# A change to a kernel

A Trainium2 kernel in Tile for eight cores. Each change is traced through the code before it is run; then its result is given, and at the end why.

## The reference

~~~python
import numpy as np
import jax
import jax.numpy as jnp
def _softmax(x, axis=-1):
    return jax.nn.softmax(x, axis=axis)
def _gelu(x):
    return jax.nn.gelu(x, approximate=True)
def _silu(x):
    return jax.nn.silu(x)
def _sigmoid(x):
    return jax.nn.sigmoid(x)
def _layernorm(x, axis=-1, eps=1e-05):
    m = jnp.mean(x, axis=axis, keepdims=True)
    v = jnp.var(x, axis=axis, keepdims=True)
    return (x - m) / jnp.sqrt(v + eps)
def _scatter_add(tgt, idx, src, axis=0):
    return tgt.at[idx].add(src)
def _segment_sum(src, seg, n):
    return jax.ops.segment_sum(src, seg, n)
kernel_name = 'mk_seq_postln_d1_jaxref_r4_96a1fb'
def setup_float32(seed: int=0):
    np.random.seed(seed)
    _w = jnp.asarray
    def _L0_attn_setup():
        import jax, jax.numpy as jnp
        import numpy as np
        B, T, D, H = (4, 512, 256, 16)
        HD = D // H
        NEG = -np.finfo(np.float32).max
        key = jax.random.key(0)
        ks = jax.random.split(key, 9)
        s = 1.0 / np.sqrt(D)
        return {'x': jax.random.normal(ks[0], (B, T, D), jnp.float32), 'wq': jax.random.normal(ks[1], (D, D), jnp.float32) * s, 'bq': jax.random.normal(ks[2], (D,), jnp.float32) * 0.02, 'wk': jax.random.normal(ks[3], (D, D), jnp.float32) * s, 'bk': jax.random.normal(ks[4], (D,), jnp.float32) * 0.02, 'wv': jax.random.normal(ks[5], (D, D), jnp.float32) * s, 'bv': jax.random.normal(ks[6], (D,), jnp.float32) * 0.02, 'wo': jax.random.normal(ks[7], (D, D), jnp.float32) * s, 'bo': jax.random.normal(ks[8], (D,), jnp.float32) * 0.02}
    _L0_attn_in = _L0_attn_setup()
    def _L0_ffn_setup():
        import jax, jax.numpy as jnp
        import numpy as np
        D_MODEL = 256
        D_FF = 1024
        NUM_EXPERTS = 8
        B, N = (16, 256)
        key = jax.random.key(0)
        ks = jax.random.split(key, 7)
        s_in = 1.0 / np.sqrt(D_MODEL)
        s_ff = 1.0 / np.sqrt(D_FF)
        return {'x': jax.random.normal(ks[0], (B, N, D_MODEL), dtype=jnp.float32), 'Wr': jax.random.uniform(ks[1], (D_MODEL, NUM_EXPERTS), jnp.float32, -s_in, s_in), 'br': jax.random.uniform(ks[2], (NUM_EXPERTS,), jnp.float32, -s_in, s_in), 'W1': jax.random.uniform(ks[3], (NUM_EXPERTS, D_MODEL, D_FF), jnp.float32, -s_in, s_in), 'b1': jax.random.uniform(ks[4], (NUM_EXPERTS, D_FF), jnp.float32, -s_in, s_in), 'W2': jax.random.uniform(ks[5], (NUM_EXPERTS, D_FF, D_MODEL), jnp.float32, -s_ff, s_ff), 'b2': jax.random.uniform(ks[6], (NUM_EXPERTS, D_MODEL), jnp.float32, -s_ff, s_ff)}
    _L0_ffn_in = _L0_ffn_setup()
    _d = {'L0_attn_x': _L0_attn_in['x'], 'L0_attn_wq': _L0_attn_in['wq'], 'L0_attn_bq': _L0_attn_in['bq'], 'L0_attn_wk': _L0_attn_in['wk'], 'L0_attn_bk': _L0_attn_in['bk'], 'L0_attn_wv': _L0_attn_in['wv'], 'L0_attn_bv': _L0_attn_in['bv'], 'L0_attn_wo': _L0_attn_in['wo'], 'L0_attn_bo': _L0_attn_in['bo'], 'L0_ffn_Wr': _L0_ffn_in['Wr'], 'L0_ffn_br': _L0_ffn_in['br'], 'L0_ffn_W1': _L0_ffn_in['W1'], 'L0_ffn_b1': _L0_ffn_in['b1'], 'L0_ffn_W2': _L0_ffn_in['W2'], 'L0_ffn_b2': _L0_ffn_in['b2']}
    _x0 = _d['L0_attn_x']
    _d['L0_attn_x'] = jax.random.normal(jax.random.fold_in(jax.random.key(0), 1), (4, 1024, 256), dtype=_x0.dtype)
    del _x0
    return _d
def reference_float32(L0_attn_x, L0_attn_wq, L0_attn_bq, L0_attn_wk, L0_attn_bk, L0_attn_wv, L0_attn_bv, L0_attn_wo, L0_attn_bo, L0_ffn_Wr, L0_ffn_br, L0_ffn_W1, L0_ffn_b1, L0_ffn_W2, L0_ffn_b2):
    def _L0_attn_ref(x, wq, bq, wk, bk, wv, bv, wo, bo):
        import jax, jax.numpy as jnp
        import numpy as np
        B, T, D, H = (4, 512, 256, 16)
        HD = D // H
        NEG = -np.finfo(np.float32).max
        b, t, d = x.shape
        def proj(w, bias):
            y = x @ w + bias
            return y.reshape(b, t, H, HD).transpose(0, 2, 1, 3)
        q = proj(wq, bq)
        k = proj(wk, bk)
        v = proj(wv, bv)
        scale = 1.0 / np.sqrt(HD).astype(np.float32)
        scores = jnp.einsum('bhqd,bhkd->bhqk', q, k) * scale
        mask = jnp.triu(jnp.full((t, t), NEG, jnp.float32), k=1)
        attn = jax.nn.softmax(scores + mask, axis=-1)
        out = jnp.einsum('bhqk,bhkd->bhqd', attn, v)
        out = out.transpose(0, 2, 1, 3).reshape(b, t, d)
        return out @ wo + bo
    def _L0_ffn_ref(x, Wr, br, W1, b1, W2, b2):
        import jax, jax.numpy as jnp
        import numpy as np
        D_MODEL = 256
        D_FF = 1024
        NUM_EXPERTS = 8
        B, N = (16, 256)
        scores = jnp.einsum('bh,he->be', x.mean(axis=1), Wr) + br
        top1 = jnp.argmax(scores, axis=-1)
        w1 = W1[top1]
        c1 = b1[top1]
        w2 = W2[top1]
        c2 = b2[top1]
        h = jax.nn.relu(jnp.einsum('bnh,bhf->bnf', x, w1) + c1[:, None, :])
        out = jnp.einsum('bnf,bfh->bnh', h, w2) + c2[:, None, :]
        return out
    x = L0_attn_x
    x = _layernorm(x + _L0_attn_ref(x, L0_attn_wq, L0_attn_bq, L0_attn_wk, L0_attn_bk, L0_attn_wv, L0_attn_bv, L0_attn_wo, L0_attn_bo), axis=-1)
    x = _layernorm(x + _L0_ffn_ref(x, L0_ffn_Wr, L0_ffn_br, L0_ffn_W1, L0_ffn_b1, L0_ffn_W2, L0_ffn_b2), axis=-1)
    return x
_drawn_inputs = setup_float32
def setup_float32(seed=0):
    import zlib
    import numpy as np
    out = dict(_drawn_inputs(seed))
    spreads = {}
    factors = {'L0_attn_bq': 8.0,
     'L0_attn_bk': 64.0,
     'L0_attn_bo': 2.962,
     'L0_ffn_b1': 4.001,
     'L0_ffn_b2': 3.171,
     'L0_attn_bv': 2.737}
    for name, (base, spread) in spreads.items():
        noise = np.random.default_rng([zlib.crc32(name.encode()), seed]).standard_normal(out[name].shape)
        drawn = base * np.exp(spread * noise) if base else spread * noise
        out[name] = jnp.asarray(drawn.astype(out[name].dtype))
    for name, factor in factors.items():
        out[name] = (out[name] * factor).astype(out[name].dtype)
    return out
def setup_inputs():
    return {k: jnp.asarray(v).astype(jnp.bfloat16) for k, v in setup_float32(0).items()}
def reference(**inputs):
    out = reference_float32(**{k: v.astype(jnp.float32) for k, v in inputs.items()})
    return jax.tree.map(lambda v: v.astype(jnp.bfloat16), out)
~~~

## The kernel

This version passes the check below.

~~~python
import concourse.bass as bass
from concourse import mybir
from concourse.libnrt import get_dma_mask_from_physical, logical_to_physical_core_id, PhysicalAddress
from concourse.masks import make_identity
BF = mybir.dt.bfloat16
F32 = mybir.dt.float32
I32 = mybir.dt.int32
U32 = mybir.dt.uint32
ACT = mybir.ActivationFunctionType
ALU = mybir.AluOpType
ET = mybir.EngineType
EPS = 1e-5
GROUP = [list(range(8))]
def input_shard_spec():
    return {"L0_attn_x": (("core_a", "core_b"), None, None)}
def _route(arm, target):
    rp = logical_to_physical_core_id(target, arm.node_id_4)
    pa = PhysicalAddress.from_phys(rp, arm.node_id_4)
    return pa, get_dma_mask_from_physical(arm.pa.phys, rp)
def kernel(tc, ins, outs):
    nc = tc.nc
    out = outs[0]
    V, S, G, PE = nc.vector, nc.scalar, nc.gpsimd, nc.tensor
    x = ins["L0_attn_x"]
    with tc.sbuf_pool(name="sb", bufs=1) as sb, tc.sbuf_pool(name="wk", bufs=2) as wk, \
            tc.psum_pool(name="ps", bufs=1) as ps:
        xn = sb.tile([128, 8, 256], BF, name="xn")
        wq = sb.tile([128, 2, 256], BF, name="wq")
        wkk = sb.tile([128, 2, 256], BF, name="wkk")
        wv = sb.tile([128, 2, 256], BF, name="wv")
        wo = sb.tile([128, 2, 256], BF, name="wo")
        brow = sb.tile([6, 128], BF, name="brow")
        b1row = sb.tile([64, 128], BF, name="b1row")
        bo = sb.tile([1, 256], BF, name="bo")
        b2 = sb.tile([1, 8, 256], BF, name="b2")
        br = sb.tile([1, 8], BF, name="br")
        wr = sb.tile([128, 2, 8], BF, name="wr")
        xo = sb.tile([128, 4, 256], BF, name="xo")
        w1 = sb.tile([128, 8, 2, 1024], BF, name="w1")
        w2 = sb.tile([128, 8, 8, 256], BF, name="w2")
        xv = x[0].rearrange("(n p) d -> p n d", p=128)
        def wview(nm):
            return ins[nm].rearrange("(k p) f -> p k f", p=128)
        nc.sync.dma_start(out=xn[:, 0:2], in_=xv[:, 0:2])
        S.dma_start(out=wkk[:], in_=wview("L0_attn_wk"))
        S.dma_start(out=wq[:], in_=wview("L0_attn_wq"))
        for i, nm in enumerate(("L0_attn_bq", "L0_attn_bk", "L0_attn_bv")):
            G.dma_start(out=brow[2 * i:2 * i + 2, :], in_=ins[nm].rearrange("(m p) -> m p", p=128))
        nc.sync.dma_start(out=xn[:, 2:4], in_=xv[:, 2:4])
        nc.sync.dma_start(out=wv[:], in_=wview("L0_attn_wv"))
        for t in range(2, 4):
            nc.sync.dma_start(out=xn[:, 2 * t:2 * t + 2], in_=xv[:, 2 * t:2 * t + 2])
        par_sp = nc.sync.partition_id() % 2
        nc.sync.dma_start(out=wo[:], in_=wview("L0_attn_wo"))
        nc.sync.dma_start(
            out=xo[:].rearrange("p n (o d) -> p n o d", o=1),
            in_=x[0].rearrange("(n p two) d -> p n two d", p=128, two=2)[:, :, bass.ds(par_sp, 1), :])
        nc.sync.dma_start(out=bo[:], in_=ins["L0_attn_bo"].rearrange("(o f) -> o f", o=1))
        nc.sync.dma_start(out=wr[:], in_=ins["L0_ffn_Wr"].rearrange("(k p) f -> p k f", p=128))
        nc.sync.dma_start(out=br[:], in_=ins["L0_ffn_br"].rearrange("(o f) -> o f", o=1))
        nc.sync.dma_start(out=b2[:], in_=ins["L0_ffn_b2"].rearrange("(o e) f -> o e f", o=1))
        nc.sync.dma_start(out=b1row[:], in_=ins["L0_ffn_b1"].rearrange("e (f p) -> (e f) p", p=128))
        for e in range(8):
            nc.sync.dma_start(out=w1[:, e], in_=ins["L0_ffn_W1"][e].rearrange("(k p) f -> p k f", p=128))
            nc.sync.dma_start(out=w2[:, e], in_=ins["L0_ffn_W2"][e].rearrange("(k p) f -> p k f", p=128))
        ident = sb.tile([128, 128], BF, name="ident")
        V.memset(ident[:], 0.0)
        make_identity(nc, ident[:], nomemset=True)
        wz = sb.tile([128, 512], BF, name="wz")
        V.memset(wz[:], 0.0)
        warm = sb.tile([1, 1], F32, name="warm")
        V.memset(warm[:], 0.0)
        S.activation(warm[:], warm[:], ACT.Exp)
        qmask = sb.tile([128, 2], F32, name="qmask")
        V.memset(qmask[:], 1.0)
        for a in range(4):
            G.affine_select(out=qmask[32 * a:32 * a + 32, 0:1], in_=qmask[32 * a:32 * a + 32, 0:1], pattern=[[0, 1]],
                            compare_op=ALU.is_ge, fill=0.0, base=15, channel_multiplier=-1)
            G.affine_select(out=qmask[32 * a:32 * a + 32, 1:2], in_=qmask[32 * a:32 * a + 32, 1:2], pattern=[[0, 1]],
                            compare_op=ALU.is_ge, fill=0.0, base=-16, channel_multiplier=1)
        m2 = sb.tile([128, 2, 64], BF, name="m2")
        V.memset(m2[:], 1.0)
        for c in range(2):
            G.affine_select(out=m2[0:64, c], in_=m2[0:64, c], pattern=[[1, 64]], compare_op=ALU.is_ge, fill=0.0,
                            base=0, channel_multiplier=-1)
            G.affine_select(out=m2[64:128, c], in_=m2[64:128, c], pattern=[[1, 64]], compare_op=ALU.is_ge, fill=0.0,
                            base=-(1 - c), channel_multiplier=-1)
        par_g = G.partition_id() % 2
        mask = sb.tile([128, 2, 64], BF, name="mask")
        for r in range(2):
            G.tensor_copy(mask[:, r:r + 1, :], m2[:, bass.ds(par_g, 1), :])
        ones = sb.tile([128, 1], BF, name="ones")
        V.memset(ones[:], 1.0)
        onesr = sb.tile([1, 128], BF, name="onesr")
        V.memset(onesr[:], 1.0)
        epst = sb.tile([128, 1], F32, name="epst")
        V.memset(epst[:], EPS)
        NP = 4
        pbuf = []
        for i in range(NP):
            pb = sb.tile([128, 2, 2, 1024], BF, name=f"pb{i}")
            V.memset(pb[:, :, :, 0:64], 0.0)
            pbuf.append(pb)
        va = []
        for t in range(4):
            v_ = sb.tile([128, 2, 16, 17], BF, name=f"va{t}")
            V.memset(v_[:, :, :, 16:17], 1.0)
            va.append(v_)
        rc = sb.tile([1, 8], F32, name="rc")
        V.memset(rc[:], 0.0)
        ev_t = [sb.tile([128, 8, 256], BF, name=f"every{t}") for t in range(4)]
        wrf = sb.tile([128, 2, 8], F32, name="wrf")
        brh = sb.tile([1, 8], F32, name="brh")
        par_pe = PE.partition_id() % 2
        def mi(dt=F32):
            if dt == F32:
                return ps.tile([128, 512], F32, name="mi", tag="mi", bufs=1)
            return ps.tile([128, 1024], BF, name="mi", tag="mi", bufs=1)
        def sct():
            return ps.tile([128, 2, 512], F32, name="sc", tag="sc", bufs=3)
        def obank():
            return ps.tile([128, 512], F32, name="o", tag="o", bufs=1)
        bcol = sb.tile([128, 6], F32, name="bcol")
        xT = [sb.tile([128, 2, 2, 2, 64], BF, name=f"xT{t}") for t in range(4)]
        kT = [sb.tile([128, 2, 256], BF, name=f"kT{t}") for t in range(4)]
        qT = [sb.tile([128, 2, 2, 128], BF, name=f"qT{t}") for t in range(4)]
        def ch_x(t, p, split=False):
            for kt in range(2):
                for b in range(2):
                    c = (kt * 2 + b) * 128
                    PE.transpose(p[:, c:c + 128], xn[:, 2 * t + b, kt * 128:kt * 128 + 128], ident[:])
            for kt in range(2):
                src = p[:, kt * 256:kt * 256 + 256].rearrange("p (b i two) -> p b two i", b=2, two=2)
                if split and kt:
                    S.copy(xT[t][:, kt], src)
                else:
                    V.tensor_copy(xT[t][:, kt], src)
        def ch_q(t, p):
            for m in range(2):
                for kt in range(2):
                    PE.matmul(p[:, m * 128:m * 128 + 128], lhsT=wq[:, kt, m * 128:m * 128 + 128],
                              rhs=xT[t][:, kt, :, bass.ds(par_pe, 1), :].rearrange("p b o i -> p b (o i)"),
                              start=kt == 0, stop=kt == 1)
            for m in range(2):
                V.scalar_tensor_tensor(
                    qT[t][:, m], p[:, m * 128:m * 128 + 128].unsqueeze(1).to_broadcast([128, 2, 128]), bcol[:, m:m + 1],
                    qmask[:].unsqueeze(2).to_broadcast([128, 2, 128]), op0=ALU.add, op1=ALU.mult)
        def ch_k(t, p, act=False):
            for m in range(2):
                for kt in range(2):
                    PE.matmul(p[:, m * 256:m * 256 + 256], lhsT=wkk[:, kt, m * 128:m * 128 + 128],
                              rhs=xT[t][:, kt].rearrange("p b two i -> p (b two i)"), start=kt == 0, stop=kt == 1)
            if act:
                for m in range(2):
                    S.activation(kT[t][:, m], p[:, m * 256:m * 256 + 256], ACT.Identity, bias=bcol[:, 2 + m:3 + m])
            else:
                V.tensor_tensor(kT[t][:], p[:, 0:512].rearrange("p (m k) -> p m k", m=2),
                                bcol[:, 2:4].unsqueeze(2).to_broadcast([128, 2, 256]), op=ALU.add)
        def ch_v(t, p):
            for b in range(2):
                for kt in range(2):
                    PE.matmul(p[:, b * 256:b * 256 + 256], lhsT=xT[t][:, kt, b].rearrange("p two i -> p (two i)"),
                              rhs=wv[:, kt], start=kt == 0, stop=kt == 1)
            V.tensor_copy(va[t][:, :, :, 0:16], p[:, 0:512].rearrange("p (b h d) -> p b h d", b=2, h=16))
        def s_piece(dst, t, u, g, s, k):
            m, rg = u // 2, 2 * (u % 2) + g
            rows = slice(32 * rg, 32 * rg + 32)
            q = qT[t][rows, m, s, 64:128] if k == 2 * t + 1 else qT[t][rows, m, s, 0:128]
            PE.matmul(dst, lhsT=kT[k // 2][rows, m, (k % 2) * 128:(k % 2) * 128 + 128], rhs=q, start=True, stop=True,
                      tile_position=(32 * rg, 0))
        def units(t):
            d = [2 * t + 1, 2 * t]
            rest = list(range(2 * t))
            if t == 0:
                return [[(0, d), (1, d)]]
            if t == 1:
                return [[(s, d + rest)] for s in range(2)]
            if t == 2:
                return [[(0, d), (1, d)], [(0, rest)], [(1, rest)]]
            return [[(0, d + rest[:2])], [(0, rest[2:])], [(1, d + rest[:2])], [(1, rest[2:])]]
        def poff(t, k):
            return 64 if k == 2 * t + 1 else 128 if k == 2 * t else 256 + 128 * k
        def unit(t, u, pb, un):
            sp = sct()
            col = 0
            segs = []
            for s, blks in un:
                c0 = col
                for k in blks:
                    w = 64 if k == 2 * t + 1 else 128
                    for g in range(2):
                        s_piece(sp[:, g, col:col + w], t, u, g, s, k)
                    col += w
                segs.append((s, col - c0, poff(t, blks[0])))
            s, w, o = segs[0]
            n = len(segs)
            if n == 2:
                S.activation(pb[:, :, :, o:o + w], sp[:, :, 0:2 * w].rearrange("p g (s w) -> p g s w", s=2),
                             ACT.Exp, scale=0.25)
            else:
                S.activation(pb[:, :, s, o:o + w], sp[:, :, 0:w], ACT.Exp, scale=0.25)
            if un[0][1][0] == 2 * t + 1:
                tgt = pb[:, :, s:s + n, 64:192]
                V.tensor_tensor(tgt, tgt, mask[:].rearrange("p a b -> p (a b)").unsqueeze(1).unsqueeze(1)
                                .to_broadcast([128, 2, n, 128]), op=ALU.mult)
        def pv(t, u, s, pb, o):
            for g in range(2):
                h = 8 * (u // 2) + 2 * (2 * (u % 2) + g) + s
                blks = [2 * t + 1, 2 * t] + list(range(2 * t))
                for i, k in enumerate(blks):
                    off = 0 if k == 2 * t + 1 else poff(t, k)
                    PE.matmul(o[:, h, :], lhsT=pb[:, g, s, off:off + 128], rhs=va[k // 2][:, k % 2, h, :],
                              start=i == 0, stop=i == len(blks) - 1)
        bop = sb.tile([1, 256], BF, name="bop")
        bvb = sb.tile([128, 2], BF, name="bvb")
        x1 = [sb.tile([128, 256], BF, name=f"x1_{t}") for t in range(4)]
        x1T = sb.tile([128, 2, 512], BF, name="x1T")
        csum = sb.tile([128, 2, 4], F32, name="csum")
        b1T = sb.tile([128, 64], F32, name="b1T")
        def rstd_dve(var):
            nv = wk.tile([128, 1], F32, name="nv")
            V.tensor_scalar(nv[:], var, scalar1=EPS, scalar2=-0.5, op0=ALU.add, op1=ALU.mult)
            ve = wk.tile([128, 1], F32, name="ve")
            V.tensor_scalar(ve[:], var, scalar1=EPS, scalar2=None, op0=ALU.add)
            y = wk.tile([128, 1], F32, name="y")
            V.tensor_scalar(y[:].bitcast(I32), ve[:].bitcast(I32), scalar1=-0.5, scalar2=float(0x5f3759df),
                            op0=ALU.mult, op1=ALU.add)
            a = wk.tile([128, 1], F32, name="a")
            for _ in range(3):
                V.scalar_tensor_tensor(a[:], y[:], nv[:], y[:], op0=ALU.mult, op1=ALU.mult)
                V.scalar_tensor_tensor(y[:], a[:], 1.5, y[:], op0=ALU.add, op1=ALU.mult)
            return y
        def rstd_act(var):
            sd = wk.tile([128, 1], F32, name="sd")
            S.activation(sd[:], var, ACT.Sqrt, bias=epst[:])
            y = wk.tile([128, 1], F32, name="yy")
            V.reciprocal(y[:], sd[:])
            return y
        def stats(y_ps):
            st = wk.tile([128, 6], F32, name="st")
            V.bn_stats(out=st[:], in_=y_ps)
            mv = wk.tile([128, 2], F32, name="mv")
            V.bn_aggr(out=mv[:], in_=st[:])
            return mv
        def scale_shift(dst, src, mv, r):
            V.tensor_scalar(dst, src, scalar1=mv[:, 0:1], scalar2=r[:], op0=ALU.subtract, op1=ALU.mult)
        def p_bo():
            p = mi()
            for kt in range(2):
                PE.matmul(p[0:1, 0:256], lhsT=bvb[:, kt:kt + 1], rhs=wo[:, kt], start=kt == 0, stop=False)
            PE.matmul(p[0:1, 0:256], lhsT=ones[0:1, :], rhs=bo[:], start=False, stop=True)
            V.tensor_copy(bop[:], p[0:1, 0:256])
        def p_b1():
            p = mi(BF)
            PE.transpose(p[:, 0:64], b1row[:], ident[0:64, 0:64])
            V.tensor_copy(b1T[:], p[:, 0:64])
        at_ = {}
        def p_norm(t, o):
            rec = wk.tile([128, 16], F32, name="rec")
            V.reciprocal(rec[:], o[:, :, 16])
            at = wk.tile([128, 16, 16], BF, name="at")
            V.tensor_tensor(at[:], o[:, :, 0:16], rec[:].unsqueeze(2).to_broadcast([128, 16, 16]), op=ALU.mult)
            at_[t] = at
        def p_at(t):
            p = mi(BF)
            at = at_[t]
            for kt in range(2):
                PE.transpose(p[:, kt * 128:kt * 128 + 128], at[:, 8 * kt:8 * kt + 8, :].rearrange("p h d -> p (h d)"),
                             ident[:])
            aT = wk.tile([128, 2, 128], BF, name="aT")
            V.tensor_copy(aT[:].rearrange("p a b -> p (a b)"), p[:, 0:256])
            at_[t] = aT
        def p_y(t, last):
            y = mi()
            PE.matmul(y[:, 0:256], lhsT=ident[:], rhs=xo[:, t], start=True, stop=False)
            PE.matmul(y[:, 0:256], lhsT=onesr[:], rhs=bop[:], start=False, stop=False)
            for kt in range(2):
                PE.matmul(y[:, 0:256], lhsT=at_[t][:, kt], rhs=wo[:, kt], start=False, stop=kt == 1)
            if last:
                mv = stats(y[:, 0:256])
                scale_shift(x1[t][:], y[:, 0:256], mv, rstd_act(mv[:, 1:2]))
            else:
                ys = wk.tile([128, 256], F32, name="ys")
                V.tensor_copy(ys[:], y[:, 0:256])
                mv = stats(ys[:])
                scale_shift(x1[t][:], ys[:], mv, rstd_dve(mv[:, 1:2]))
        def p_c(t):
            p = mi()
            for kt in range(2):
                PE.matmul(p[:, kt:kt + 1], lhsT=x1[t][:, kt * 128:kt * 128 + 128], rhs=ones[:], start=True, stop=True)
            V.tensor_copy(csum[:, :, t], p[:, 0:2])
        def p_xt(t, last):
            p = mi(BF)
            for kt in range(2):
                PE.transpose(p[:, kt * 128:kt * 128 + 128], x1[t][:, kt * 128:kt * 128 + 128], ident[:])
            dst = x1T[:, :, t * 128:t * 128 + 128]
            src = p[:, 0:256].rearrange("p (a b) -> p a b", a=2)
            (S.copy if last else V.tensor_copy)(dst, src)
        def main(cc):
            cc.wait_entry_barrier(synchronizes=[rc[:]] + [e[:] for e in ev_t])
            with tc.manual_schedule(engines={ET.PE, ET.Activation}):
                attention()
            G.tensor_copy(wrf[:], wr[:])
            G.tensor_scalar(brh[:], br[:], scalar1=0.5, scalar2=None, op0=ALU.mult)
            router(cc)
        def attention():
            wo_ = obank()
            for _ in range(5):
                PE.matmul(wo_[:], lhsT=ident[:], rhs=wz[:], start=True, stop=True)
            A = sct()
            ch_x(0, A[:, 0].bitcast(BF), split=True)
            bp = A[:, 1].bitcast(BF)
            PE.transpose(bp[:, 0:6], brow[:], ident[0:6, 0:6])
            V.tensor_copy(bcol[:], bp[:, 0:6])
            B = sct()
            ch_q(0, B[:, 0])
            ch_k(0, B[:, 1], act=True)
            ch_x(1, mi(BF))
            C = sct()
            ch_v(0, C[:, 0])
            ob = obank()
            ch_k(1, ob)
            G.tensor_copy(bvb[:], bcol[:, 4:6])
            fill = [(0, lambda: ch_q(1, mi())), (1, lambda: ch_v(1, mi())), (2, p_bo)]
            for t, st in ((2, 4), (3, 12)):
                for j, f in enumerate((lambda p, t=t: ch_x(t, p), lambda p, t=t: ch_q(t, p), lambda p, t=t: ch_k(t, p),
                                       lambda p, t=t: ch_v(t, p))):
                    fill.append((st + j, (lambda f=f, j=j: f(mi(BF if j == 0 else F32)))))
            fill.append((26, p_b1))
            pvs = []
            n = q = 0
            for t in range(4):
                o = [None]
                for u in range(4):
                    pb = pbuf[q % NP]
                    q += 1
                    us = units(t)
                    for i, un in enumerate(us):
                        unit(t, u, pb, un)
                        ready = n + 3
                        if i == len(us) - 1 or (t == 3 and i == 1) or (t == 2 and i == 1):
                            both = t == 0
                            for s in ((0, 1) if both else (0,) if i != len(us) - 1 else (1,)):
                                pvs.append((ready, t, u, s, pb, o))
                        if t == 1 and i == 0:
                            pvs.append((ready, t, u, 0, pb, o))
                        fill.sort(key=lambda z: z[0])
                        if fill and fill[0][0] <= n:
                            fill.pop(0)[1]()
                        while pvs and pvs[0][0] <= n:
                            run_pv(pvs.pop(0), fill, n)
                        n += 1
            while fill:
                fill.pop(0)[1]()
            while pvs:
                run_pv(pvs.pop(0), None, n)
        def run_pv(item, fill, n):
            _, t, u, s, pb, o = item
            if o[0] is None:
                o[0] = obank()
            ov = o[0][:, 0:272].rearrange("p (h d) -> p h d", h=16)
            pv(t, u, s, pb, ov)
            if u == 3 and s == 1:
                if t == 3:
                    sq = sb.tile([1, 1], F32, name="sq")
                    S.activation(sq[:], pb[0:1, 0, 1, 1023:1024], ACT.Sqrt)
                p_norm(t, ov)
                if t < 3:
                    fill += [(n + 2, lambda: p_at(t)), (n + 3, lambda: p_y(t, False)), (n + 7, lambda: p_c(t)),
                             (n + 8, lambda: p_xt(t, False))]
                else:
                    p_at(3)
                    p_y(3, True)
                    p_c(3)
                    p_xt(3, True)
        def router(cc):
            rs = sb.tile([128, 2], F32, name="rs")
            V.tensor_reduce(rs[:], csum[:], axis=mybir.AxisListType.X, op=ALU.add)
            pr = obank()
            for kt in range(2):
                PE.matmul(pr[0:1, 0:8], lhsT=rs[:, kt:kt + 1], rhs=wrf[:, kt], start=kt == 0, stop=kt == 1)
            sc = sb.tile([1, 8], F32, name="scr")
            V.scalar_tensor_tensor(sc[:], pr[0:1, 0:8], 1.0 / 1024.0, brh[:], op0=ALU.mult, op1=ALU.add)
            wp = mi()
            for _ in range(10):
                PE.matmul(wp[:], lhsT=ident[:], rhs=x1T[:, 0], start=True, stop=True)
            for arm in tc.SwitchCoreId([ET.Pool], n=128):
                pa, _ = _route(arm, arm.logical ^ 1)
                cc.remote_dma(rc[:], sc[:], remote_sem=cc.sems[4], pid=pa.pnc, routing_id=pa.rid, dma_engine_mask=0x1)
            cc.wait_inc(cc.sems[4], 1, acquire=[rc[:]])
            tot = sb.tile([1, 8], F32, name="tot")
            V.tensor_add(tot[:], sc[:], rc[:])
            mx = sb.tile([1, 8], F32, name="mx")
            ix = sb.tile([1, 8], U32, name="ix")
            V.max(mx[:], tot[:])
            V.max_index(ix[:], mx[:], tot[:])
            ev = nc.values_load(ix[0:1, 0:1], engines=[ET.PE, ET.Activation, ET.DVE], min_val=0, max_val=7,
                                skip_runtime_bounds_check_because="max_index over eight scores is in 0..7")
            with tc.manual_schedule(engines={ET.PE, ET.Activation, ET.DVE}):
                ffn(cc, ev)
        def ffn(cc, ev):
            b1v = b1T[:].rearrange("p (e f) -> p e f", e=8)
            hT = [sb.tile([128, 512], BF, name=f"hT{f}") for f in range(8)]
            for f in range(8):
                if f % 2 == 0:
                    ph = sct()
                for kt in range(2):
                    PE.matmul(ph[:, f % 2], lhsT=w1[:, bass.ds(ev, 1), kt, f * 128:f * 128 + 128].rearrange("p o f -> p (o f)"),
                              rhs=x1T[:, kt], start=kt == 0, stop=kt == 1)
                if f % 2 == 0:
                    S.activation(hT[f][:], ph[:, f % 2], ACT.Relu, bias=b1v[:, bass.ds(ev, 1), f])
                else:
                    V.tensor_scalar(hT[f][:], ph[:, f % 2], scalar1=b1v[:, bass.ds(ev, 1), f], scalar2=0.0,
                                    op0=ALU.add, op1=ALU.max)
            ys = [mi()[:, 0:256], obank()[:, 0:256]] + [sct()[:, 0, 0:256] for _ in range(2)]
            for t in range(4):
                yy = ys[t]
                PE.matmul(yy, lhsT=ident[:], rhs=x1[t][:], start=True, stop=False)
                PE.matmul(yy, lhsT=onesr[:], rhs=b2[:, bass.ds(ev, 1), :].rearrange("p o f -> p (o f)"), start=False, stop=False)
                for f in range(8):
                    PE.matmul(yy, lhsT=hT[f][:, t * 128:t * 128 + 128],
                              rhs=w2[:, bass.ds(ev, 1), f, :].rearrange("p o f -> p (o f)"), start=False, stop=f == 7)
                mv = stats(yy)
                scale_shift(ev_t[t][:, 0], yy, mv, rstd_act(mv[:, 1:2]))
            for arm in tc.SwitchCoreId([ET.Pool, ET.SP], n=128):
                me = arm.logical % 8
                root = arm.logical - me
                for t in range(4):
                    if me:
                        pa, mk = _route(arm, root)
                        cc.remote_dma(ev_t[t][:, me], ev_t[t][:, 0], remote_sem=cc.sems[t], pid=pa.pnc,
                                      routing_id=pa.rid, dma_engine_mask=mk)
                    else:
                        if t == 0:
                            cc.wait_entry_barrier(synchronizes=[e[:] for e in ev_t])
                        tot_inc = 0
                        for r in range(1, 8):
                            rp = logical_to_physical_core_id(root + r, arm.node_id_4)
                            tot_inc += bin(get_dma_mask_from_physical(rp, arm.pa.phys)).count("1")
                        cc.wait_inc(cc.sems[t], tot_inc, acquire=[ev_t[t][:]])
                        nc.sync.dma_start(
                            out=out[:, 256 * t:256 * t + 256, :].rearrange("b (i two) d -> i b (two d)", two=2),
                            in_=ev_t[t][:].rearrange("p (b c) d -> p b (c d)", b=4))
        with tc.collective(replica_groups=GROUP, shared_outs=[rc[:]] + [e[:] for e in ev_t], sems=5) as cc:
            main(cc)
~~~

## The check

Each version is built for the chip and then run in the instruction-level simulator with its race detector on. The run must end, and the outputs must be finite and agree with the reference within bounds. A version can fail by a data race, a semaphore race, a deadlock, NaN or inf, wrong values, a read of memory that it has not written, or a refusal by the build. The simulator fills memory that was never written with NaN and refuses most reads of bytes that still belong to an earlier tile. Tile gives a tile its slot at its first write; tiles of one tag take their slots in the order in which the code first writes them, while other ready work may be reordered; a deadlock over slots is found when the kernel is built. The race detector takes semaphore waits and drains, with what follows from them, as order. Queue order serves between TensorE's matmuls and transposes, except in the row-tile case below; on another engine it does not order a compute instruction's write after an earlier compute instruction's read, whatever the distance. It also counts as data races, when nothing orders them, two engines on one PSUM bank and 32-partition quadrant, reads included; two matmuls from different row tiles of one tiling mode into one bank and quadrant; and two Pool instructions in which different Q7 cores both read or both write the same 16 partitions, the cores being counted from each operand's start partition. A wait on an engine's compute instruction covers its earlier compute instructions. Most reads of SBUF or PSUM bytes last written under another tensor's name are refused, padding included.

## Change 1, to the kernel above

~~~diff
--- before.py
+++ after.py
@@ -32,7 +32,7 @@
         brow = sb.tile([6, 128], BF, name="brow")
         b1row = sb.tile([64, 128], BF, name="b1row")
         bo = sb.tile([1, 256], BF, name="bo")
-        b2 = sb.tile([1, 8, 256], BF, name="b2")
+        b2 = sb.tile([128, 8, 256], BF, name="b2")
         br = sb.tile([1, 8], BF, name="br")
         wr = sb.tile([128, 2, 8], BF, name="wr")
         xo = sb.tile([128, 4, 256], BF, name="xo")
@@ -42,12 +42,12 @@
         def wview(nm):
             return ins[nm].rearrange("(k p) f -> p k f", p=128)
         nc.sync.dma_start(out=xn[:, 0:2], in_=xv[:, 0:2])
-        S.dma_start(out=wkk[:], in_=wview("L0_attn_wk"))
         S.dma_start(out=wq[:], in_=wview("L0_attn_wq"))
+        nc.sync.dma_start(out=wkk[:], in_=wview("L0_attn_wk"))
         for i, nm in enumerate(("L0_attn_bq", "L0_attn_bk", "L0_attn_bv")):
             G.dma_start(out=brow[2 * i:2 * i + 2, :], in_=ins[nm].rearrange("(m p) -> m p", p=128))
         nc.sync.dma_start(out=xn[:, 2:4], in_=xv[:, 2:4])
-        nc.sync.dma_start(out=wv[:], in_=wview("L0_attn_wv"))
+        S.dma_start(out=wv[:], in_=wview("L0_attn_wv"))
         for t in range(2, 4):
             nc.sync.dma_start(out=xn[:, 2 * t:2 * t + 2], in_=xv[:, 2 * t:2 * t + 2])
         par_sp = nc.sync.partition_id() % 2
@@ -58,16 +58,16 @@
         nc.sync.dma_start(out=bo[:], in_=ins["L0_attn_bo"].rearrange("(o f) -> o f", o=1))
         nc.sync.dma_start(out=wr[:], in_=ins["L0_ffn_Wr"].rearrange("(k p) f -> p k f", p=128))
         nc.sync.dma_start(out=br[:], in_=ins["L0_ffn_br"].rearrange("(o f) -> o f", o=1))
-        nc.sync.dma_start(out=b2[:], in_=ins["L0_ffn_b2"].rearrange("(o e) f -> o e f", o=1))
+        nc.sync.dma_start(out=b2[0:1], in_=ins["L0_ffn_b2"].rearrange("(o e) f -> o e f", o=1))
         nc.sync.dma_start(out=b1row[:], in_=ins["L0_ffn_b1"].rearrange("e (f p) -> (e f) p", p=128))
         for e in range(8):
             nc.sync.dma_start(out=w1[:, e], in_=ins["L0_ffn_W1"][e].rearrange("(k p) f -> p k f", p=128))
             nc.sync.dma_start(out=w2[:, e], in_=ins["L0_ffn_W2"][e].rearrange("(k p) f -> p k f", p=128))
+        wz = sb.tile([128, 512], BF, name="wz")
+        V.memset(wz[:], 0.0)
         ident = sb.tile([128, 128], BF, name="ident")
         V.memset(ident[:], 0.0)
         make_identity(nc, ident[:], nomemset=True)
-        wz = sb.tile([128, 512], BF, name="wz")
-        V.memset(wz[:], 0.0)
         warm = sb.tile([1, 1], F32, name="warm")
         V.memset(warm[:], 0.0)
         S.activation(warm[:], warm[:], ACT.Exp)
@@ -91,8 +91,10 @@
             G.tensor_copy(mask[:, r:r + 1, :], m2[:, bass.ds(par_g, 1), :])
         ones = sb.tile([128, 1], BF, name="ones")
         V.memset(ones[:], 1.0)
-        onesr = sb.tile([1, 128], BF, name="onesr")
-        V.memset(onesr[:], 1.0)
+        onesr = sb.tile([128, 128], BF, name="onesr")
+        G.memset(onesr[:], 0.0)
+        G.memset(onesr[0:1, :], 1.0)
+        G.memset(b2[:], 0.0)
         epst = sb.tile([128, 1], F32, name="epst")
         V.memset(epst[:], EPS)
         NP = 4
@@ -111,47 +113,51 @@
         ev_t = [sb.tile([128, 8, 256], BF, name=f"every{t}") for t in range(4)]
         wrf = sb.tile([128, 2, 8], F32, name="wrf")
         brh = sb.tile([1, 8], F32, name="brh")
+        def bank(k, dt=F32):
+            n = 512 if dt == F32 else 1024
+            return ps.tile([128, n], dt, name=f"bank{k}", tag=f"bank{k}{n}", bufs=1, offset=2048 * k)
+        def mi(dt=F32):
+            return bank(6, dt)
+        def obank():
+            return bank(7)
+        scn = [0]
+        def sct():
+            k = scn[0] % 3
+            scn[0] += 1
+            return ps.tile([128, 2, 512], F32, name=f"sc{k}", tag=f"sc{k}", bufs=1, offset=4096 * k)
+        wb = obank()
+        for _ in range(5):
+            PE.matmul(wb[:], lhsT=wz[:, 0:128], rhs=wz[:], start=True, stop=True)
         par_pe = PE.partition_id() % 2
-        def mi(dt=F32):
-            if dt == F32:
-                return ps.tile([128, 512], F32, name="mi", tag="mi", bufs=1)
-            return ps.tile([128, 1024], BF, name="mi", tag="mi", bufs=1)
-        def sct():
-            return ps.tile([128, 2, 512], F32, name="sc", tag="sc", bufs=3)
-        def obank():
-            return ps.tile([128, 512], F32, name="o", tag="o", bufs=1)
         bcol = sb.tile([128, 6], F32, name="bcol")
         xT = [sb.tile([128, 2, 2, 2, 64], BF, name=f"xT{t}") for t in range(4)]
         kT = [sb.tile([128, 2, 256], BF, name=f"kT{t}") for t in range(4)]
         qT = [sb.tile([128, 2, 2, 128], BF, name=f"qT{t}") for t in range(4)]
-        def ch_x(t, p, split=False):
+        def ch_x(t, p, act=False):
             for kt in range(2):
                 for b in range(2):
                     c = (kt * 2 + b) * 128
                     PE.transpose(p[:, c:c + 128], xn[:, 2 * t + b, kt * 128:kt * 128 + 128], ident[:])
             for kt in range(2):
                 src = p[:, kt * 256:kt * 256 + 256].rearrange("p (b i two) -> p b two i", b=2, two=2)
-                if split and kt:
-                    S.copy(xT[t][:, kt], src)
-                else:
-                    V.tensor_copy(xT[t][:, kt], src)
-        def ch_q(t, p):
-            for m in range(2):
+                (S.copy if act else V.tensor_copy)(xT[t][:, kt], src)
+        def ch_q(t, p, ms=(0, 1)):
+            for m in ms:
                 for kt in range(2):
                     PE.matmul(p[:, m * 128:m * 128 + 128], lhsT=wq[:, kt, m * 128:m * 128 + 128],
                               rhs=xT[t][:, kt, :, bass.ds(par_pe, 1), :].rearrange("p b o i -> p b (o i)"),
                               start=kt == 0, stop=kt == 1)
-            for m in range(2):
+            for m in ms:
                 V.scalar_tensor_tensor(
                     qT[t][:, m], p[:, m * 128:m * 128 + 128].unsqueeze(1).to_broadcast([128, 2, 128]), bcol[:, m:m + 1],
                     qmask[:].unsqueeze(2).to_broadcast([128, 2, 128]), op0=ALU.add, op1=ALU.mult)
-        def ch_k(t, p, act=False):
-            for m in range(2):
+        def ch_k(t, p, act=False, ms=(0, 1)):
+            for m in ms:
                 for kt in range(2):
                     PE.matmul(p[:, m * 256:m * 256 + 256], lhsT=wkk[:, kt, m * 128:m * 128 + 128],
                               rhs=xT[t][:, kt].rearrange("p b two i -> p (b two i)"), start=kt == 0, stop=kt == 1)
             if act:
-                for m in range(2):
+                for m in ms:
                     S.activation(kT[t][:, m], p[:, m * 256:m * 256 + 256], ACT.Identity, bias=bcol[:, 2 + m:3 + m])
             else:
                 V.tensor_tensor(kT[t][:], p[:, 0:512].rearrange("p (m k) -> p m k", m=2),
@@ -211,11 +217,13 @@
                     off = 0 if k == 2 * t + 1 else poff(t, k)
                     PE.matmul(o[:, h, :], lhsT=pb[:, g, s, off:off + 128], rhs=va[k // 2][:, k % 2, h, :],
                               start=i == 0, stop=i == len(blks) - 1)
-        bop = sb.tile([1, 256], BF, name="bop")
+        bop = sb.tile([128, 256], BF, name="bop")
+        G.memset(bop[:], 0.0)
         bvb = sb.tile([128, 2], BF, name="bvb")
         x1 = [sb.tile([128, 256], BF, name=f"x1_{t}") for t in range(4)]
         x1T = sb.tile([128, 2, 512], BF, name="x1T")
-        csum = sb.tile([128, 2, 4], F32, name="csum")
+        c012 = sb.tile([128, 2], F32, name="c012")
+        c3 = sb.tile([128, 2], F32, name="c3")
         b1T = sb.tile([128, 64], F32, name="b1T")
         def rstd_dve(var):
             nv = wk.tile([128, 1], F32, name="nv")
@@ -249,7 +257,7 @@
             for kt in range(2):
                 PE.matmul(p[0:1, 0:256], lhsT=bvb[:, kt:kt + 1], rhs=wo[:, kt], start=kt == 0, stop=False)
             PE.matmul(p[0:1, 0:256], lhsT=ones[0:1, :], rhs=bo[:], start=False, stop=True)
-            V.tensor_copy(bop[:], p[0:1, 0:256])
+            V.tensor_copy(bop[0:1, :], p[0:1, 0:256])
         def p_b1():
             p = mi(BF)
             PE.transpose(p[:, 0:64], b1row[:], ident[0:64, 0:64])
@@ -284,18 +292,27 @@
                 V.tensor_copy(ys[:], y[:, 0:256])
                 mv = stats(ys[:])
                 scale_shift(x1[t][:], ys[:], mv, rstd_dve(mv[:, 1:2]))
-        def p_c(t):
+        def p_cx(t, last):
             p = mi()
-            for kt in range(2):
-                PE.matmul(p[:, kt:kt + 1], lhsT=x1[t][:, kt * 128:kt * 128 + 128], rhs=ones[:], start=True, stop=True)
-            V.tensor_copy(csum[:, :, t], p[:, 0:2])
-        def p_xt(t, last):
-            p = mi(BF)
-            for kt in range(2):
-                PE.transpose(p[:, kt * 128:kt * 128 + 128], x1[t][:, kt * 128:kt * 128 + 128], ident[:])
+            pb = p[:].bitcast(BF)
+            for kt in range(2):
+                PE.matmul(p[:, 256 + kt:257 + kt], lhsT=x1[t][:, kt * 128:kt * 128 + 128], rhs=ones[:], start=True, stop=True)
+            if last:
+                V.tensor_copy(c3[:], p[:, 256:258])
+                p = bank(0, BF)
+                pb = p[:]
+            for kt in range(2):
+                PE.transpose(pb[:, kt * 128:kt * 128 + 128], x1[t][:, kt * 128:kt * 128 + 128], ident[:])
             dst = x1T[:, :, t * 128:t * 128 + 128]
-            src = p[:, 0:256].rearrange("p (a b) -> p a b", a=2)
-            (S.copy if last else V.tensor_copy)(dst, src)
+            src = pb[:, 0:256].rearrange("p (a b) -> p a b", a=2)
+            if last:
+                S.copy(dst, src)
+                return
+            V.tensor_copy(dst, src)
+            if t == 0:
+                V.tensor_copy(c012[:], p[:, 256:258])
+            else:
+                V.tensor_tensor(c012[:], c012[:], p[:, 256:258], op=ALU.add)
         def main(cc):
             cc.wait_entry_barrier(synchronizes=[rc[:]] + [e[:] for e in ev_t])
             with tc.manual_schedule(engines={ET.PE, ET.Activation}):
@@ -304,29 +321,46 @@
             G.tensor_scalar(brh[:], br[:], scalar1=0.5, scalar2=None, op0=ALU.mult)
             router(cc)
         def attention():
-            wo_ = obank()
-            for _ in range(5):
-                PE.matmul(wo_[:], lhsT=ident[:], rhs=wz[:], start=True, stop=True)
-            A = sct()
-            ch_x(0, A[:, 0].bitcast(BF), split=True)
-            bp = A[:, 1].bitcast(BF)
-            PE.transpose(bp[:, 0:6], brow[:], ident[0:6, 0:6])
-            V.tensor_copy(bcol[:], bp[:, 0:6])
-            B = sct()
-            ch_q(0, B[:, 0])
-            ch_k(0, B[:, 1], act=True)
-            ch_x(1, mi(BF))
-            C = sct()
-            ch_v(0, C[:, 0])
-            ob = obank()
-            ch_k(1, ob)
+            b0, b1, b2_, b3, b4, b5 = bank(0, BF), bank(1, BF), bank(2, BF), bank(3, BF), bank(4), bank(5)
+            for kt, p in ((0, b0), (1, b1)):
+                for b in range(2):
+                    PE.transpose(p[:, b * 128:b * 128 + 128], xn[:, b, kt * 128:kt * 128 + 128], ident[:])
+                src = p[:, 0:256].rearrange("p (b i two) -> p b two i", b=2, two=2)
+                (S.copy if kt else V.tensor_copy)(xT[0][:, kt], src)
+            PE.transpose(b2_[:, 0:6], brow[:], ident[0:6, 0:6])
+            V.tensor_copy(bcol[:], b2_[:, 0:6])
+            ch_x(1, b3, act=True)
+            ch_q(0, b4, (0,))
+            ch_k(0, b5, True, (0,))
+            g6, g7 = mi(), obank()
+            ch_q(0, g6, (1,))
+            ch_k(0, g7, True, (1,))
             G.tensor_copy(bvb[:], bcol[:, 4:6])
-            fill = [(0, lambda: ch_q(1, mi())), (1, lambda: ch_v(1, mi())), (2, p_bo)]
-            for t, st in ((2, 4), (3, 12)):
-                for j, f in enumerate((lambda p, t=t: ch_x(t, p), lambda p, t=t: ch_q(t, p), lambda p, t=t: ch_k(t, p),
-                                       lambda p, t=t: ch_v(t, p))):
-                    fill.append((st + j, (lambda f=f, j=j: f(mi(BF if j == 0 else F32)))))
-            fill.append((26, p_b1))
+            def extra(n):
+                if n == 0:
+                    ch_q(1, bank(4))
+                    ch_k(1, bank(5))
+                if n == 1:
+                    ch_v(0, mi())
+                    ch_v(1, obank())
+            fill = {}
+            def at(n, f):
+                while n in fill:
+                    n += 1
+                fill[n] = f
+            def chunk_at(t, steps):
+                fs = (lambda: ch_x(t, mi(BF)), lambda: ch_q(t, mi()), lambda: ch_k(t, mi()), lambda: ch_v(t, mi()))
+                for st, f in zip(steps, fs):
+                    at(st, f)
+            chunk_at(2, (3, 5, 7, 9))
+            chunk_at(3, (11, 13, 15, 17))
+            at(6, p_bo)
+            at(36, p_b1)
+            post_at = {0: (12, 14, 19), 1: (16, 18, 23), 2: (28, 30, 34)}
+            for t, (a_, y_, c_) in post_at.items():
+                at(a_, lambda t=t: p_at(t))
+                at(y_, lambda t=t: p_y(t, False))
+                at(c_, lambda t=t: p_cx(t, False))
             pvs = []
             n = q = 0
             for t in range(4):
@@ -337,24 +371,19 @@
                     us = units(t)
                     for i, un in enumerate(us):
                         unit(t, u, pb, un)
-                        ready = n + 3
-                        if i == len(us) - 1 or (t == 3 and i == 1) or (t == 2 and i == 1):
-                            both = t == 0
-                            for s in ((0, 1) if both else (0,) if i != len(us) - 1 else (1,)):
-                                pvs.append((ready, t, u, s, pb, o))
-                        if t == 1 and i == 0:
-                            pvs.append((ready, t, u, 0, pb, o))
-                        fill.sort(key=lambda z: z[0])
-                        if fill and fill[0][0] <= n:
-                            fill.pop(0)[1]()
+                        extra(n)
+                        done = {0: ((0, 1),), 1: ((0,), (1,)), 2: ((), (0,), (1,)), 3: ((), (0,), (), (1,))}[t][i]
+                        for s in done:
+                            pvs.append((n + 3, t, u, s, pb, o))
+                        if n in fill:
+                            fill.pop(n)()
                         while pvs and pvs[0][0] <= n:
-                            run_pv(pvs.pop(0), fill, n)
+                            run_pv(pvs.pop(0))
                         n += 1
-            while fill:
-                fill.pop(0)[1]()
+            assert not fill, fill
             while pvs:
-                run_pv(pvs.pop(0), None, n)
-        def run_pv(item, fill, n):
+                run_pv(pvs.pop(0))
+        def run_pv(item):
             _, t, u, s, pb, o = item
             if o[0] is None:
                 o[0] = obank()
@@ -365,23 +394,18 @@
                     sq = sb.tile([1, 1], F32, name="sq")
                     S.activation(sq[:], pb[0:1, 0, 1, 1023:1024], ACT.Sqrt)
                 p_norm(t, ov)
-                if t < 3:
-                    fill += [(n + 2, lambda: p_at(t)), (n + 3, lambda: p_y(t, False)), (n + 7, lambda: p_c(t)),
-                             (n + 8, lambda: p_xt(t, False))]
-                else:
+                if t == 3:
                     p_at(3)
                     p_y(3, True)
-                    p_c(3)
-                    p_xt(3, True)
+                    p_cx(3, True)
         def router(cc):
-            rs = sb.tile([128, 2], F32, name="rs")
-            V.tensor_reduce(rs[:], csum[:], axis=mybir.AxisListType.X, op=ALU.add)
-            pr = obank()
-            for kt in range(2):
-                PE.matmul(pr[0:1, 0:8], lhsT=rs[:, kt:kt + 1], rhs=wrf[:, kt], start=kt == 0, stop=kt == 1)
+            pr = bank(1)
+            for i, c in enumerate((c012, c3)):
+                for kt in range(2):
+                    PE.matmul(pr[0:1, 0:8], lhsT=c[:, kt:kt + 1], rhs=wrf[:, kt], start=i + kt == 0, stop=i + kt == 2)
             sc = sb.tile([1, 8], F32, name="scr")
             V.scalar_tensor_tensor(sc[:], pr[0:1, 0:8], 1.0 / 1024.0, brh[:], op0=ALU.mult, op1=ALU.add)
-            wp = mi()
+            wp = bank(2)
             for _ in range(10):
                 PE.matmul(wp[:], lhsT=ident[:], rhs=x1T[:, 0], start=True, stop=True)
             for arm in tc.SwitchCoreId([ET.Pool], n=128):
@@ -402,21 +426,22 @@
             b1v = b1T[:].rearrange("p (e f) -> p e f", e=8)
             hT = [sb.tile([128, 512], BF, name=f"hT{f}") for f in range(8)]
             for f in range(8):
-                if f % 2 == 0:
-                    ph = sct()
+                ph = bank(f % 4)
                 for kt in range(2):
-                    PE.matmul(ph[:, f % 2], lhsT=w1[:, bass.ds(ev, 1), kt, f * 128:f * 128 + 128].rearrange("p o f -> p (o f)"),
+                    PE.matmul(ph[:], lhsT=w1[:, bass.ds(ev, 1), kt, f * 128:f * 128 + 128].rearrange("p o f -> p (o f)"),
                               rhs=x1T[:, kt], start=kt == 0, stop=kt == 1)
                 if f % 2 == 0:
-                    S.activation(hT[f][:], ph[:, f % 2], ACT.Relu, bias=b1v[:, bass.ds(ev, 1), f])
+                    S.activation(hT[f][:], ph[:], ACT.Relu, bias=b1v[:, bass.ds(ev, 1), f])
                 else:
-                    V.tensor_scalar(hT[f][:], ph[:, f % 2], scalar1=b1v[:, bass.ds(ev, 1), f], scalar2=0.0,
+                    V.tensor_scalar(hT[f][:], ph[:], scalar1=b1v[:, bass.ds(ev, 1), f], scalar2=0.0,
                                     op0=ALU.add, op1=ALU.max)
-            ys = [mi()[:, 0:256], obank()[:, 0:256]] + [sct()[:, 0, 0:256] for _ in range(2)]
+            ys = [bank(4 + t) for t in range(4)]
             for t in range(4):
-                yy = ys[t]
+                yy = ys[t][:, 0:256]
                 PE.matmul(yy, lhsT=ident[:], rhs=x1[t][:], start=True, stop=False)
                 PE.matmul(yy, lhsT=onesr[:], rhs=b2[:, bass.ds(ev, 1), :].rearrange("p o f -> p (o f)"), start=False, stop=False)
+            for t in range(4):
+                yy = ys[t][:, 0:256]
                 for f in range(8):
                     PE.matmul(yy, lhsT=hT[f][:, t * 128:t * 128 + 128],
                               rhs=w2[:, bass.ds(ev, 1), f, :].rearrange("p o f -> p (o f)"), start=False, stop=f == 7)
~~~

### Trace

1. Hunks, in order.
- `b2` becomes `[128, 8, 256]`. The DMA for `wkk` moves to the sync queue and the one for `wv` to S. The `b2` load now targets `b2[0:1]`. `wz` is made before `ident`.
- `onesr` becomes `[128, 128]` with two Pool memsets, and `G.memset(b2[:], 0.0)` is added.
- `bank(k)` tiles are pinned at `2048 * k`, and `sct` rotates over `sc0..sc2` at `4096 * k`. Five warm-up matmuls go to bank 7 during setup.
- `ch_x` takes `act` in place of `split`; `ch_q` and `ch_k` gain the argument `ms`. `bop` has 128 rows, zeroed on Pool. `csum` is replaced by `c012` and `c3`, and `p_c`/`p_xt` merge into `p_cx`.
- The attention prologue, `fill` table and `pvs` bookkeeping are rewritten. The router contracts `c012` and `c3`. The FFN uses banks 0..3 for hidden values and 4..7 for outputs.

2. Moved loads. `wkk`, `wq` and `wv` keep one writer each, all ahead of their readers. HWDGE serves both sync and S, so only the issuing queue changes. No byte loses its producer.

3. `onesr`: `G.memset(onesr[:], 0.0)`, then `G.memset(onesr[0:1, :], 1.0)`. Both start at partition 0, so the same Q7 core covers partitions 0..15 in each; Tile orders the write after the write. The result is row 0 ones and rows 1..127 zero, so a 128-row contraction selects row 0 of the moving operand.

4. `bop`: `G.memset(bop[:], 0.0)` stands before `p_bo`, whose copy is `V.tensor_copy(bop[0:1, :], p[0:1, 0:256])`. Zeroes come first and the row later, so row 0 holds the bias when `p_y` reads it. Rows 1..127 are finite zeros.

5. `b2`: is the order the same there? The code first writes `nc.sync.dma_start(out=b2[0:1], ...)`. Only further down, after `onesr`, comes `G.memset(b2[:], 0.0)`. It covers all 128 partitions, row 0 included. Tile tracks the write-after-write dependency in code order, so the memset waits for the load and then clears row 0. No later line writes `b2`. After it, all 8 × 256 entries of row 0 are 0.0.

6. Who reads it? `PE.matmul(yy, lhsT=onesr[:], rhs=b2[:, bass.ds(ev, 1), :]..., start=False, stop=False)` adds 1.0 × 0.0 for every expert and token, so the reference's `c2[:, None, :]` is absent. The values are finite and ordered: no race, no unwritten bytes. Size: `L0_ffn_b2` is uniform within ±1/32, multiplied by 3.171, so within ±0.099 with RMS about 0.057. The residual `x1` has unit spread per row, and the final layernorm divides by something near 1. The output therefore shifts by about 0.05 RMS and up to about 0.1, in every token, well above bf16 rounding. The mean subtraction removes only the mean of the 256 entries. The remaining question is whether something stops the run earlier.

7. PSUM overlays at the start. `b0..b3` sit on banks 0..3, and `b4`, `b5` on 4 and 5; `g6`, `g7` on 6 and 7. `b0`, `b1` are drained by V and S copies before `sc0` (banks 0, 1) is written at n = 0. `sc1` at n = 1 takes banks 2, 3 after `bcol` and `ch_x(1, b3)` are read out. `extra(0)` uses banks 4, 5 after the prologue's uses; `sc2` takes them at n = 2, with the reads of `extra(0)` already written in the code. No tile is needed after its overlay's first write, so no slot cycle shows. How the builder treats `offset=` is not printed beyond these calls.

8. Bank 7: `wb`, `g7`, then `ch_v(1, obank())` at n = 1, then the t = 0 output tile at n = 3. Its last PV is ready at 6, followed by `p_norm(0)`; t = 1 opens its tile at n = 7. Lifetimes follow one another.

9. The `fill` keys are 3, 5, 7, 9; 11, 13, 15, 17; 6; 36; 12, 14, 19; 16, 18, 23; 28, 30, 34. All differ. There are 4 + 8 + 12 + 16 = 40 units, n = 0..39, so every key fires and `assert not fill` holds. `p_norm(0)` runs at 6 before `p_at(0)` at 12; t = 1 ends with ready 11 + 3 = 14, before 16; t = 2 with 23 + 3 = 26, before 28. Chunk t = 2 finishes V at 9 before units at 12; chunk t = 3 at 17 before 24.

10. `done` by t: t = 0 gives both s at its one unit; t = 1 gives s = 0, then 1; t = 2 gives none, 0, 1; t = 3 gives none, 0, none, 1. Each s is queued only after its last score piece was exponentiated. `pbuf` is reused four u values later, with the PVs of its old contents already written.

11. `p_cx`: the column sums go to fp32 columns 256 and 257, and the bf16 transposes to bytes 0..511 of the same bank, columns 0..127. Do the transposes destroy the sums? The Trainium skill's PSUM page says clearing removes written-bits and leaves data outside the output alone, and nothing accumulates there afterwards. The sums survive. For the last chunk, `c3` is copied and the transposes go to bank 0, whose score tiles have been exponentiated.

12. Router flags: `i + kt` runs 0, 1, 1, 2, so there is one start and one stop. `c012` is set at t = 0 and added to at t = 1 and 2; `c3` adds the fourth chunk. The total matches the old reduction.

13. FFN: `ph = bank(f % 4)` is read by ACT or DVE before its next use four steps on. Outputs in banks 4..7 are separate accumulation groups, each opened by the identity matmul. No flag clears a neighbour, since each has its own bank.

14. Weighing. The schedule, overlays and accumulation flags hold on the printed lines; the only residual doubt about the build is the pinned PSUM tags. The load of `b2` is erased by a later memset on every schedule, so the expert output bias vanishes. The run should end with finite outputs that miss the reference by several hundredths throughout. Wrong values are expected.

Verdict before the run: it gives wrong values (chance of passing: 5 in 100).

### Result

The version gave wrong values.

~~~text
AssertionError: relative error 5.716389e-02 > 2e-2
assert 0.05716388501467657 < 0.02
~~~

## Trying a fix

Steps 5 and 6 found this: `G.memset(b2[:], 0.0)` clears row 0 after its load. The message's relative error 5.716389e-02, over the 2e-2 bound, matches their missing bias of about 0.057 RMS. The load must follow the memset; `bop` and `onesr` already have that order.

~~~diff
--- before.py
+++ after.py
@@ -59,5 +59,4 @@
         nc.sync.dma_start(out=wr[:], in_=ins["L0_ffn_Wr"].rearrange("(k p) f -> p k f", p=128))
         nc.sync.dma_start(out=br[:], in_=ins["L0_ffn_br"].rearrange("(o f) -> o f", o=1))
-        nc.sync.dma_start(out=b2[0:1], in_=ins["L0_ffn_b2"].rearrange("(o e) f -> o e f", o=1))
         nc.sync.dma_start(out=b1row[:], in_=ins["L0_ffn_b1"].rearrange("e (f p) -> (e f) p", p=128))
         for e in range(8):
@@ -96,4 +95,5 @@
         G.memset(onesr[0:1, :], 1.0)
         G.memset(b2[:], 0.0)
+        nc.sync.dma_start(out=b2[0:1], in_=ins["L0_ffn_b2"].rearrange("(o e) f -> o e f", o=1))
         epst = sb.tile([128, 1], F32, name="epst")
         V.memset(epst[:], EPS)
~~~

The load becomes the last writer of row 0, and Tile makes it wait for the memset and the FFN matmuls wait for it. Rows 1 to 127 stay zero, so the 128-row contraction adds exactly the chosen expert's bias. No tile, bank or semaphore is added. The failing run ended with finite values and reported no race. The small risk is a second numeric error hidden behind the missing bias. Chance of passing: 94 in 100.

The patched version passed the check.

The pass confirms that the reversed order of load and memset was the fault and that no second numeric error above the limit hid behind it; the patched version was not run on a chip. The patch cures the fault. It keeps the 128-row `b2` and gives up only the load's early place: in code order it now follows all `w1` and `w2` loads on the sync queue. `bop` and `onesr` need no mending.

## Why change 1 failed

Tile orders overlapping writes as the code writes them, so where the zeroing memset covers the live row of a padded operand, that row survives only if its own write is the later one. The rule is program order of two writes to the same bytes; it comes from the code. Before the change `b2` had one row and no memset, so the load was its only writer. A chip would be harmed likewise (not run): the program itself orders the clear after the load.

The trace in hindsight. The forecast was right. Step 5 decided it by following `b2` from its load to the late memset, and step 6 sized the loss: 3.171/32 = 0.0991, over √3 = 0.0572, against 0.05716 reported. Steps 5 and 6 hold. Recounted: 4 + 8 + 12 + 16 = 40 units, all `fill` keys distinct, `i + kt` running 0, 1, 1, 2. Step 7 left `offset=` open as unprinted builder behaviour, and step 14 repeated the doubt. The patched version keeps the pinned banks and passed, which settles it for the build and the simulator.

To carry over. When a one-row operand is widened to 128 partitions with zero padding, check that the zeroing memset stands before the write of the live row in code order, or leaves that row out.
